# A change to a kernel

A Trainium2 kernel in raw Bass. Each change is traced through the code before it is run; then its result is given, and at the end why.

## The inputs

From the reference program:

~~~python
kernel_name = 'mk_vit_tower_cls_d1_tok_img512_r4_086c2f'
~~~

The reference program's inputs, by name, type and shape:

~~~text
x: float32 [64, 2, 104, 104]
cls_tok: float32 [1, 1, 128]
L0_tok_gamma: float32 [10, 104, 104]
L0_tok_beta: float32 [10, 104, 104]
L0_tok_W: float32 [128, 10, 8, 8]
L0_tok_b: float32 [128]
L0_attn_Wq: float32 [128, 128]
L0_attn_Wk: float32 [128, 128]
L0_attn_Wv: float32 [128, 128]
L0_attn_memory0: float32 [128, 128]
L0_ffn_W: float32 [7, 160, 160]
L0_ffn_b: float32 [7, 160]
~~~

## The kernel

This version passes the check below. Parts that the changes do not touch are left out, as marked.

~~~python
from contextlib import ExitStack
import concourse.bass as bass
from concourse import mybir
F32 = mybir.dt.float32
F32R = mybir.dt.float32r
ALU = mybir.AluOpType
ACT = mybir.ActivationFunctionType
AX = mybir.AxisListType
P = 128
B = 64
E = 128
S = 104
HALF = 4
N = S // (2 * HALF)
PATCHES = N * N
SHIFTS = 5
LR = 0.01
LN_EPS = 1e-5
TOK_EPS = 1e-7
PIXELS = 2 * SHIFTS * S * S
TILES = (PATCHES + 1) // 2
PER_GROUP = 4
GROUPS = (TILES + PER_GROUP - 1) // PER_GROUP
TOKENS = 2 * PER_GROUP
COLS = TOKENS * B
EARLY = 5
LEAD = 2
START = -LEAD * PER_GROUP
CONV_END = 71
ROW_SLOTS = 4
ROW = (N + N + 1) * B
RING = 2 * N
G_SLOTS = 10
VALUE_SLOTS = 8
STATE_SLOTS = 8
H_SLOTS = 5
H2_SLOTS = 6
OUT_SLOTS = 6
PRODUCTS = 3
TERM_ROWS = PRODUCTS * TOKENS * 2
STAT_CHUNKS = [(0, 16), (16, 16), (32, 20), (52, 16), (68, 16), (84, 12), (96, 8)]
STATS = [(0, 4, "mid", 3), (100, 4, "mid", 3), (0, 4, "edge", 2), (100, 4, "edge", 2),
         (4, 48, "edge", 3), (52, 44, "edge", 3), (96, 4, "edge", 3)] + [(4 * q, 4, "mid", 5) for q in range(1, 25)]
WQ, WK, WV, MEM, IDENT, SAME = range(6)
def tokens_of(g):
    return range(TOKENS * g, min(TOKENS * g + TOKENS, PATCHES))
def tiles_of(g):
    return range(PER_GROUP * g, min(PER_GROUP * g + PER_GROUP, TILES))
TOP, BOTTOM = 3, 1
LAST_ROW = N * (N - 1)
# ... lines 51 to 64 left out
def conv_items(g):
    return [(g, s, a, n) for s in range(SHIFTS) for a, n in pieces(g, s)]
LATE_ITEMS = [item for g in range(EARLY, GROUPS) for item in conv_items(g)]
LATE_COST = [n for _, _, _, n in LATE_ITEMS]
FIRST = (2, 2, 1, 1, 1, 1, 1, 1)
def late_item_step(i):
    if i < sum(FIRST):
        return START + next(k for k in range(len(FIRST)) if i < sum(FIRST[:k + 1]))
    return int(sum(LATE_COST[sum(FIRST):i]) / sum(LATE_COST[sum(FIRST):]) * CONV_END)
ITEM_STEPS = [late_item_step(i) for i in range(len(LATE_ITEMS))]
GROUP_STEP = {g: max(st for (gi, _, _, _), st in zip(LATE_ITEMS, ITEM_STEPS) if gi == g) for g in range(EARLY, GROUPS)}
def last_group_of_row(r):
    return (N * r + N - 1) // TOKENS
TAIL = PER_GROUP * (GROUPS - 4)
BACK = 4
def sum_step(t):
    return t - t % PER_GROUP + 1 + t % PER_GROUP // 2
def add_step(g):
    return PER_GROUP * g + 2 * PER_GROUP - 1
def affine_step(g):
    return add_step(g) + 1 + PER_GROUP
def finish_step(t):
    return affine_step(t // PER_GROUP) + 1 + t % PER_GROUP
LAST = GROUPS - 2
LAST_TILES = range(PER_GROUP * LAST, TILES)
EARLY_ROWS = 4
BY_SCALAR = ((2, 4), (3, 4), (4, 3))
BY_VECTOR = ((4, 4),)
ROW_4_TOKENS = {-7: (0, 5), -6: (5, 4), -4: (9, 4)}
EARLY_TOKENS = TOKENS * EARLY
CORNER = 3 * N
def pool_scales(r, s):
    return SHIFTS * (r - 1) + s + 1 - len([at for at in BY_SCALAR + BY_VECTOR if at <= (r, s)])
FIRST_SCALES = (-7, -5, -4, -3, -2)
def scale_step(r, s):
    if r == EARLY_ROWS:
        return FIRST_SCALES[s]
    g = last_group_of_row(r - 2)
    steps = [st for (gi, si, _, _), st in zip(LATE_ITEMS, ITEM_STEPS) if gi == g and si == s]
    return 1 + max(steps)
LATE_SCALES = [(r, s, scale_step(r, s)) for r in range(EARLY_ROWS, N) for s in range(SHIFTS)
               if (r, s) not in BY_SCALAR + BY_VECTOR + ((N - 1, BOTTOM + 1),)]
def tower(nc, x_rows, x_windows, first_offsets, first_gamma, gamma, beta, weight, top_weight, last_row, smalls, bias, owners, cls_tok,
          out, parked):
    with ExitStack() as ctx:
        def sb(name, shape, dtype=F32):
            return ctx.enter_context(nc.sbuf_tensor(name, shape, dtype))
        def pb(name):
            return ctx.enter_context(nc.psum_tensor(name, [P, 512], F32))
        def sem(name):
            return ctx.enter_context(nc.semaphore(name))
# ... lines 116 to 154 left out
        powers = sb("powers", [P, 12])
# ... lines 156 to 163 left out
        var = sb("var", [P, GROUPS + BACK, 2 * PER_GROUP + 1])
        rstd = sb("rstd", [P, GROUPS + BACK, 2 * PER_GROUP + 1])
# ... lines 166 to 173 left out
        h2 = [spare[:, (H_SLOTS + i) * width:(H_SLOTS + i + 1) * width] for i in range(H2_SLOTS)]
# ... lines 175 to 262 left out
        out_done = sem("out_done")
        h2_ready = sem("h2_ready")
        ln2_stats_ready = sem("ln2_stats_ready")
# ... lines 266 to 268 left out
        ln2_affine_ready = sem("ln2_affine_ready")
        result_ready = sem("result_ready")
        last_three_ready = sem("last_three_ready")
        pool_finished = sem("pool_finished")
        out_scaled = sem("out_scaled")
        pool_h2_ready = sem("pool_h2_ready")
        last_stored = sem("last_stored")
        def tile_no(t):
            return t + 2
        def states_to(t):
            return 1 + 2 * (t + 1)
        def gain_of(t):
            return ln2_gain[:, ln2_col(t):ln2_col(t) + 1]
        def shift_of(t):
            return ln2_shift[:, ln2_col(t):ln2_col(t) + 1]
        def out_bank(g):
            return {LAST - 1: turn_ps, LAST: conv_ps[0], LAST + 1: first_ps}.get(g, out_ps)
        def early_bank(g):
            return turn_ps if g == 0 else first_ps if g % 2 else second_ps
        def turn_bank(g):
            return turn_ps if g <= LAST else conv_ps[0]
        def vr_bank(t):
            if t in (1, 3):
                return second_ps
            if t in LAST_TILES[2:]:
                return second_ps if t % 2 else first_ps
            return conv_ps[1] if t >= TAIL + PER_GROUP and t % 2 == 0 else vr_ps
        def rho_of(t):
            return last_rstd[:, t - LAST_TILES[0]:t - LAST_TILES[0] + 1] if t in LAST_TILES else rstd[
                :, t // PER_GROUP, t % PER_GROUP:t % PER_GROUP + 1]
        def high_of(g):
            return last_high[:] if g > LAST else g_high[:, g % 2, 0:len(tiles_of(g)) * E]
        def low_of(g):
            return last_low[:] if g > LAST else g_low[:, g % 2, 0:len(tiles_of(g)) * E]
        def ln2_tiles(g):
            return LAST_TILES if g == LAST else tiles_of(g)
        def ln2_part(buf, g):
            return buf[:, g + BACK, PER_GROUP:PER_GROUP + len(ln2_tiles(g)) + (g == 0)]
        def banks_of(t):
            g = t // PER_GROUP
            if g == LAST - 1:
                return turn_ps, conv_ps[0]
            if g == LAST:
                return conv_ps[1], vr_ps
            return (second_ps, None) if g > LAST else (first_ps, second_ps)
        def ln2_col(t):
            return t if t < PER_GROUP else t + 1
        def ln2_cols(g):
            return ln2_col(ln2_tiles(g)[0]), ln2_col(ln2_tiles(g)[-1]) + (2 if g == 0 else 1)
        def last_cols(part):
            return (ln2_col(LAST_TILES[0]), ln2_col(LAST_TILES[3])) if part == 0 else (ln2_col(LAST_TILES[3]), ln2_col(TILES - 1) + 1)
        def last_part(buf, part):
            at = PER_GROUP + 3 * part
            return buf[:, LAST + BACK, at:at + 3 - part]
        def wait_scaled(eng, s, a, n):
            last = (a + n - 1) // N
            if a // N == 0:
                eng.wait_ge(scaled_first, s + 1)
            if a + n - 1 == CORNER:
                eng.wait_ge(corner_scaled, s + 1)
                last -= 1
            if (last, s) in BY_SCALAR:
                eng.wait_ge(scaled_by_scalar, BY_SCALAR.index((last, s)) + 1)
            elif (last, s) in BY_VECTOR:
                eng.wait_ge(scaled_by_vector, 1)
            elif last > 0:
                eng.wait_ge(scaled_rows, pool_scales(last, s))
        def wait_group(eng, g):
            if g < EARLY:
                eng.wait_ge(g_whole, g + 1)
            else:
                eng.wait_ge(g_ready, g + 1)
        def tile_of(buf, slots, t):
            at = (t % PER_GROUP) * E
            return buf[t // PER_GROUP % slots][:, at:at + E]
        def scale_shift(eng, r, s):
            offsets = (r if s < 3 else r - 1) % ROW_SLOTS
            right = N + (s - 1) % 2
            window = rows[:, r % ROW_SLOTS, 0:N] if s == 0 else rows[:, offsets, right:right + N]
            skip = 1 if r * N == CORNER else 0
            gains = gam_first[:, s] if r == 0 else gam[:, s, r * N + skip:r * N + N]
            if (r, s) == (N - 1, BOTTOM):
                gains = bottom[:, E:E + N]
            at = r % 2 * N
            return eng.tensor_tensor(scaled[:, s, at + skip:at + N], window[:, skip:N],
                                     gains.unsqueeze(2).to_broadcast([P, N - skip, B]), ALU.mult)
        block = ctx.enter_context(nc.Block())
        @block.sync
        def _(sp):
            def load_row(r):
                if r >= ROW_SLOTS:
                    sp.wait_ge(scaled_rows, pool_scales(r - 3, SHIFTS - 1))
                    sp.wait_ge(scaled_by_scalar, len([at for at in BY_SCALAR if at[0] <= r - 3]))
                    if r - 3 >= EARLY_ROWS:
                        sp.wait_ge(scaled_by_vector, 1)
                    if r - 3 >= CORNER // N:
                        sp.wait_ge(corner_scaled, SHIFTS)
                sp.dma_start(rows[:, r % ROW_SLOTS], x_windows[:, r]).then_inc(row_in[r % ROW_SLOTS], 16)
            def load_images(i):
                row, count = STAT_CHUNKS[i]
                sp.dma_start(images[:, row:row + count], x_rows[:, row:row + count]).then_inc(images_in[i], 16)
            def store(g):
                sp.wait_ge(result_ready, g + 1)
                if g in (LAST - 2, LAST - 1):
                    sp.wait_ge(pool_finished, g - LAST + 3)
                count = len(tiles_of(g))
                block_of = result[g % OUT_SLOTS].rearrange("p (k e) -> p k e", e=E)
                for half in range(2):
                    sp.dma_start(out[:, bass.ds(1 + TOKENS * g + half, count, 2)],
                                 block_of[half * B:half * B + B, 0:count]).then_inc(stored[g % OUT_SLOTS], 16)
            sp.dma_start(gam_first[:], first_gamma).then_inc(first_gamma_in, 16)
            sp.dma_start(rows[:, 0, 0:N], x_windows[:, 0, 0:N]).then_inc(row_in[0], 16)
            sp.dma_start(wt[:], weight).then_inc(weight_in, 16)
            sp.dma_start(rows[:, 0, N:2 * N + 1], x_windows[:, 0, N:2 * N + 1]).then_inc(first_right_in, 16)
# ... lines 383 to 411 left out
            for t in range(START, TAIL):
                if t == 0:
                    sp.dma_start(bottom[:], last_row).then_inc(bottom_in, 16)
                while next_row < N and (next_row - 3 < EARLY_ROWS or scale_step(next_row - 3, SHIFTS - 1) < t):
                    load_row(next_row)
                    next_row += 1
                for g in range(GROUPS):
                    if finish_step(PER_GROUP * g + PER_GROUP - 1) + 1 == t:
                        if g == 0:
                            sp.wait_ge(result_ready, 1)
                            sp.dma_start(out[:, 0], cls_result[B:P]).then_inc(cls_stored, 16)
                        store(g)
            for g in range(GROUPS):
                if finish_step(PER_GROUP * g + PER_GROUP - 1) + 1 >= TAIL and g < LAST:
                    store(g)
            sp.wait_ge(result_ready, LAST + 2)
            sp.wait_ge(last_three_ready, 1)
            at = (H_SLOTS + H2_SLOTS + LAST % OUT_SLOTS) * width
            sp.dma_start(out[:, bass.ds(1 + TOKENS * LAST, PER_GROUP + 1, 2)],
                         spare[0:B, at:at + (PER_GROUP + 1) * E].rearrange("p (k e) -> p k e", e=E)).then_inc(last_stored, 16)
            for i in range(OUT_SLOTS):
                sp.wait_ge(stored[i], 32 * len([g for g in range(LAST) if g % OUT_SLOTS == i]))
            sp.wait_ge(cls_stored, 16)
            sp.wait_ge(last_stored, 32)
        @block.tensor
        def _(pe):
            def conv(item):
                g, s, a, n = item
                if s == 0 and a == tokens_of(g)[0] and g >= 2:
                    pe.wait_ge(g_ready, g - 1)
                wait_scaled(pe, s, a, n)
                at, first = (a - tokens_of(g)[0]) * B, s == 0 and a == tokens_of(g)[0]
                held = wt[:, s]
                if s == TOP and a < N:
                    pe.wait_ge(top_in, 16)
                    held = top_wt[:]
# ... lines 448 to 459 left out
            def conv_shifts(g, a, z):
                for item in conv_items(g):
                    if a <= item[1] < z:
                        conv(item)
            def late_conv(t, half):
                share = [i for i, st in enumerate(ITEM_STEPS) if st == t]
                mid = (len(share) + 1) // 2
                for i in share[:mid] if half == 0 else share[mid:]:
                    conv(LATE_ITEMS[i])
            def early(g):
                if g > 2:
                    pe.wait_ge(g_whole, g - 1)
                pe.matmul(early_bank(g)[:, 0:COLS], terms[:, g], own_scales[:], start=True, stop=True).then_inc(early_terms, 1)
            def turn(g):
                wait_group(pe, g)
                if 0 < g <= LAST:
                    pe.wait_ge(h_ready, g)
                for i in range(len(tiles_of(g))):
                    last = pe.transpose(turn_bank(g)[:, i * E:i * E + E], g_t[:, g % G_SLOTS, i * E:i * E + E],
                                        small[:, IDENT])
                last.then_inc(turned, 1)
            def vr(t):
                g, at = t // PER_GROUP, (t % PER_GROUP) * E
                pe.wait_ge(low_ready, g + 1)
                if t == 1:
                    pe.wait_ge(g_whole, EARLY)
                if t in LAST_TILES[2:4]:
                    pe.wait_ge(state_ready, states_to(TAIL + 3))
                else:
                    pe.wait_ge(vr_ready, tile_no(t) - (2 if t >= TAIL + PER_GROUP or 0 < t < PER_GROUP else 1))
                for i, (x, w) in enumerate(((low_of(g), w_high), (high_of(g), w_low), (high_of(g), w_high))):
                    last = pe.matmul(vr_bank(t)[:, 0:2 * E], x[:, at:at + E], w[:], start=(i == 0), stop=(i == 2))
                last.then_inc(vr_done, 1)
            def products(g):
                tiles = tiles_of(g)
                pe.wait_ge(vr_ready, tile_no(tiles[-1]))
                for t in tiles:
                    at, slot = (t % PER_GROUP) * E, t % VALUE_SLOTS
# ... lines 498 to 500 left out
                    if t < TILES - 1:
                        second = pe.matmul(second_bank[:, at:at + E], values[B:P, slot, 0], values[B:P, slot, 1], start=True,
                                           stop=True, skip_group_check=True)
                first.then_inc(first_done, len(tiles))
                if tiles[-1] < TILES - 1:
                    second.then_inc(second_done, len(tiles))
            def reads(g):
                tiles = tiles_of(g)
                for t in tiles:
                    at = (t % PER_GROUP) * E
                    pe.wait_ge(state_ready, min(states_to(t), states_to(TILES - 1) - 1))
                    for half in range(2 if t < TILES - 1 else 1):
                        a = half * B
                        last = pe.matmul(out_bank(g)[a:a + B, at:at + E], g_t[:, g % G_SLOTS, at + a:at + a + B],
                                         state[:, t % STATE_SLOTS, half], start=True, stop=True, skip_group_check=True)
                last.then_inc(out_done, len(tiles))
            def step(t):
                g, i = t // PER_GROUP, t % PER_GROUP
                if t == START:
                    late_conv(t, 0)
                if i == 0 and g + LEAD < GROUPS:
                    turn(g + LEAD)
                if t > START:
                    late_conv(t, 0)
                if t + PER_GROUP >= 0:
                    vr(t + PER_GROUP)
                if t == TAIL - 1:
                    turn(LAST)
                if t in (START + 1, START + 2):
                    early(t - START + 2)
                late_conv(t, 1)
                if i == 0 and g >= 0:
                    if g > 0:
                        pe.wait_ge(state_ready, states_to(t - 1))
                    products(g)
                    if g > 0:
                        pe.wait_ge(h2_ready, tile_no(t - PER_GROUP - 1))
                        reads(g - 1)
            def tail():
# ... lines 540 to 546 left out
                vr(TAIL + 6)
                pe.wait_ge(h2_ready, tile_no(TAIL - PER_GROUP - 1))
                reads(g - 1)
                vr(TAIL + 7)
# ... lines 551 to 555 left out
                vr(TAIL + 11)
                pe.wait_ge(h2_ready, tile_no(TAIL - 1))
                reads(g)
                products(LAST)
# ... lines 560 to 628 left out
        def _(act):
            def group_out(g):
                cols = len(tokens_of(g)) * B
                if g < EARLY:
                    act.wait_ge(conv_step, SHIFTS * (g + 1))
                else:
                    act.wait_ge(group_done, g - EARLY + 1)
                if g >= G_SLOTS:
                    act.wait_ge(out_done, tile_no(tiles_of(g - G_SLOTS)[-1]))
                act.copy(g_t[:, g % G_SLOTS, 0:cols], conv_ps[g % 2][:, 0:cols]).then_inc(g_ready, 1)
            def scale_token(t, s):
                r, j = t // N, t % N
                window = rows[:, r % ROW_SLOTS, j] if s == 0 else rows[
                    :, (r if s < 3 else r - 1) % ROW_SLOTS, N + (s - 1) % 2 + j]
                return act.activation(scaled[:, s, t % RING], window, ACT.Identity, scale=gam[:, s, t:t + 1])
            def scale_here(r, s):
                for j in range(1 if r * N == CORNER else 0, N):
                    last = scale_part(r, s, j)
                last.then_inc(scaled_by_scalar, 1)
            def scale_part(r, s, j):
                act.wait_ge(row_in[r % ROW_SLOTS], 16 * (r // ROW_SLOTS + 1))
                act.wait_ge(gamma_in, 16)
                act.wait_ge(conv_step, SHIFTS * last_group_of_row(r - 2) + s + 1)
                return scale_token(r * N + j, s)
            def high(g):
                wait_group(act, g)
                if 2 <= g <= LAST:
                    act.wait_ge(vr_done, tile_no(tiles_of(g - 2)[-1]))
                act.copy(high_of(g), g_t[:, g % G_SLOTS, 0:len(tiles_of(g)) * E]).then_inc(high_ready, 1)
            def rows_out(g):
                act.wait_ge(turned, g + 1)
                if g >= H_SLOTS:
                    act.wait_ge(h2_ready, tile_no(tiles_of(g - H_SLOTS)[-1]))
                cols = len(tiles_of(g)) * E
                act.activation(h[g % H_SLOTS][:, 0:cols], turn_bank(g)[:, 0:cols], ACT.Identity,
                               scale=moments[:, 4:5]).then_inc(h_ready, 1)
            def values_out(t):
                act.wait_ge(vr_done, tile_no(t))
                act.wait_ge(rho_ready, min(t // PER_GROUP, LAST) + 2)
                act.activation(values[:, t % VALUE_SLOTS].rearrange("p a e -> p (a e)"), vr_bank(t)[:, 0:2 * E], ACT.Identity,
                               scale=rho_of(t)).then_inc(vr_ready, 1)
            def finish(t):
                g = t // PER_GROUP
                act.wait_ge(ln2_affine_ready, LAST + 2 if t in LAST_TILES[3:] else min(g, LAST) + 1)
                if t == tiles_of(g)[0] and g >= OUT_SLOTS:
                    act.wait_ge(stored[g % OUT_SLOTS], 32 * (g // OUT_SLOTS))
                return act.activation(tile_of(result, OUT_SLOTS, t), tile_of(h2, H2_SLOTS, t), ACT.Identity,
                                      scale=gain_of(t), bias=shift_of(t))
            def finish_next(t):
                last = finish(t)
                if t % PER_GROUP == PER_GROUP - 1:
                    last.then_inc(result_ready, 1)
            def out_copy(t):
                g, at = t // PER_GROUP, (t % PER_GROUP) * E
                act.wait_ge(out_done, tile_no(tiles_of(g)[-1]))
                act.activation(tile_of(h2, H2_SLOTS, t), out_bank(g)[:, at:at + E], ACT.Identity,
                               scale=rho_of(t)).then_inc(out_scaled, 1)
            def finish_cls():
                act.wait_ge(ln2_affine_ready, 1)
                act.activation(cls_result[:], cls_h2[:], ACT.Identity, scale=ln2_gain[:, PER_GROUP:PER_GROUP + 1],
                               bias=ln2_shift[:, PER_GROUP:PER_GROUP + 1])
            def step(t):
                g, i = t // PER_GROUP, t % PER_GROUP
                if i == 0 and g + LEAD < GROUPS:
                    high(g + LEAD)
                if t < 0 and i == 0:
                    rows_out(g + LEAD)
                if t + PER_GROUP >= 0:
                    values_out(t + PER_GROUP)
                if t >= 0 and i == 0 and g + LEAD < GROUPS:
                    rows_out(g + LEAD)
                if t in ROW_4_TOKENS:
                    first, count = ROW_4_TOKENS[t]
                    for j in range(first, first + count):
                        last = scale_part(EARLY_ROWS, SHIFTS - 2, j)
                    if first + count == N:
                        last.then_inc(scaled_by_scalar, 1)
                if t == finish_step(0):
                    finish_cls()
                for k in range(TILES):
                    if finish_step(k) == t < TAIL - 2:
                        finish_next(k)
                for done, st in GROUP_STEP.items():
                    if st == t:
                        group_out(done)
            def tail():
# ... lines 715 to 721 left out
                values_out(TAIL + 7)
                finish_next(TAIL - 15)
                values_out(LAST_TILES[0])
                finish_next(TAIL - 14)
                finish_next(TAIL - 13)
                for t in LAST_TILES[1:4]:
                    values_out(t)
                finish_next(TAIL - 12)
                for t in range(TAIL, TAIL + 4):
                    out_copy(t)
                for t in range(TAIL - 11, TAIL - 8):
                    finish_next(t)
                for t in range(TAIL + 4, TAIL + 8):
                    out_copy(t)
                values_out(LAST_TILES[4])
                for t in range(TAIL - 8, TAIL):
                    finish_next(t)
                finish(TAIL)
                finish(TAIL + 1).then_inc(result_ready, 1)
                finish(TAIL + 4)
                finish(TAIL + 5)
                finish(TAIL + 6).then_inc(result_ready, 1)
                act.wait_ge(stored[LAST % OUT_SLOTS], 32 * (LAST // OUT_SLOTS))
                finish(LAST_TILES[0])
                finish(LAST_TILES[1])
                finish(LAST_TILES[4]).then_inc(result_ready, 2)
                act.wait_ge(result_ready, LAST + 2)
                act.wait_ge(last_three_ready, 1)
                act.dma_start(out[:, bass.ds(2 + TOKENS * LAST, PER_GROUP, 2)],
                              result[LAST % OUT_SLOTS].rearrange("p (k e) -> p k e", e=E)[B:P]).then_inc(last_stored, 16)
            act.dma_start(cls_col[:], cls_tok.rearrange("(e o) -> e o", o=1)).then_inc(cls_in, 16)
            act.dma_start(cls_h[B:P], cls_tok.partition_broadcast(B)).then_inc(cls_in, 16)
            act.wait_ge(owners_zero, 1)
            act.dma_start(own[0:TERM_ROWS], owners).then_inc(owners_in, 16)
            act.dma_start(bias_col[:], bias.rearrange("(e o) -> e o", o=1)).then_inc(owners_in, 16)
            act.wait_ge(zeros_ready, 1)
# ... lines 758 to 762 left out
            act.wait_ge(ones_ready, 1)
            act.activation(center[:], small[:, IDENT], ACT.Identity, bias=powers[:, 11:12]).then_inc(centered, 1)
            act.wait_ge(weight_means_ready, 3)
            for i, (w, dst) in enumerate(((WQ, wq_c), (WK, wk_c))):
# ... lines 767 to 809 left out
        def _(dve):
            def whole(g):
                dve.wait_ge(early_terms, g + 1)
                dve.wait_ge(g_ready, g + 1)
                dve.tensor_tensor(g_t[:, g % G_SLOTS], early_bank(g)[:, 0:COLS], g_t[:, g % G_SLOTS],
                                  ALU.add).then_inc(g_whole, 1)
            def ln1_stats_of(t):
                g = t // PER_GROUP
                dve.wait_ge(h_ready, g + 1)
                op = dve.bn_stats(ln1_stats[:, t + 1], tile_of(h, H_SLOTS, t))
                if t == tiles_of(g)[-1]:
                    op.then_inc(ln1_stats_ready, 1)
            def first_state(t):
                dve.wait_ge(first_done, t + 1)
                if t >= STATE_SLOTS:
                    dve.wait_ge(out_done, tile_no(t - STATE_SLOTS))
                dve.wait_ge(state_ready, states_to(t - 1))
                at = (t % PER_GROUP) * E
                dve.tensor_tensor(state[:, t % STATE_SLOTS, 0], banks_of(t)[0][:, at:at + E], state[:, (t - 1) % STATE_SLOTS, 1],
                                  ALU.add).then_inc(state_ready, 1)
            def second_state(t):
                dve.wait_ge(second_done, t + 1)
                dve.wait_ge(state_ready, states_to(t) - 1)
                at = (t % PER_GROUP) * E
                dve.tensor_tensor(state[:, t % STATE_SLOTS, 1], banks_of(t)[1][:, at:at + E], state[:, t % STATE_SLOTS, 0],
                                  ALU.add).then_inc(state_ready, 1)
            def ln1_moments(tiles):
                dve.wait_ge(ln1_stats_ready, tiles[-1] // PER_GROUP + 2)
                for t in tiles:
                    last = dve.bn_aggr(ln1_mv[:, t + 1], ln1_stats[:, t + 1])
                last.then_inc(ln1_mv_ready, 1)
            def ln1_variance(tiles, to):
                a, z = tiles[0] + 1, tiles[-1] + 2
                dve.wait_ge(ln1_mv_ready, min(tiles[0] // PER_GROUP, LAST) + 2)
                dve.tensor_scalar(to, ln1_mv[:, a:z, 1], powers[:, 10:11], moments[:, 3:4], ALU.add,
                                  ALU.mult).then_inc(ln1_var_ready, 1)
            def add_out(t):
                g, at, a = t // PER_GROUP, (t % PER_GROUP) * E, P if t < TILES - 1 else B
                bank = out_bank(g)
                dve.wait_ge(out_done, tile_no(tiles_of(g)[-1]))
                if t % PER_GROUP == 0 and g >= H2_SLOTS:
                    dve.wait_ge(result_ready, g - H2_SLOTS + 1)
                dve.scalar_tensor_tensor(tile_of(h2, H2_SLOTS, t)[0:a], bank[0:a, at:at + E], rho_of(t)[0:a],
                                         tile_of(h, H_SLOTS, t)[0:a], ALU.mult, ALU.add).then_inc(h2_ready, 1)
            def ln2_stats_of(t):
                if TAIL <= t < LAST_TILES[0]:
                    dve.wait_ge(pool_h2_ready, t // PER_GROUP - TAIL // PER_GROUP + 1)
                else:
                    dve.wait_ge(h2_ready, tile_no(t if t < TAIL else t - 2 * PER_GROUP))
                dve.bn_stats(ln2_stats[:, ln2_col(t)], tile_of(h2, H2_SLOTS, t)).then_inc(ln2_stats_ready, 1)
            def finish_here(t):
                return dve.tensor_scalar(tile_of(result, OUT_SLOTS, t), tile_of(h2, H2_SLOTS, t), gain_of(t), shift_of(t),
                                         ALU.mult, ALU.add)
            def add_cls():
                dve.wait_ge(out_done, 1)
                dve.scalar_tensor_tensor(cls_h2[B:P], out_ps[B:P, 0:E], cls_rho[B:P], cls_h[B:P], ALU.mult,
                                         ALU.add).then_inc(h2_ready, 1)
            def cls_stats():
                dve.wait_ge(h2_ready, 1)
                dve.bn_stats(ln2_stats[:, PER_GROUP], cls_h2[:]).then_inc(ln2_stats_ready, 1)
            def group_stats(g):
                for t in tiles_of(g):
                    ln2_stats_of(t)
            def ln2_moments(g, part=0):
                a, z = ln2_cols(g) if g < LAST else last_cols(part)
                dve.wait_ge(ln2_stats_ready, z)
                for c in range(a, z):
                    last = dve.bn_aggr(ln2_mv[:, c], ln2_stats[:, c])
                last.then_inc(ln2_mv_ready, 1)
            def ln2_variance(g, part=0):
                a, z = ln2_cols(g) if g < LAST else last_cols(part)
                dve.wait_ge(ln2_mv_ready, g + 1 + part)
                to = ln2_part(var, g) if g < LAST else last_part(var, part)
                dve.tensor_scalar(to, ln2_mv[:, a:z, 1], LN_EPS, None, ALU.add).then_inc(ln2_var_ready, 1)
            def ln2_affine(g, part=0):
                a, z = ln2_cols(g) if g < LAST else last_cols(part)
                roots = ln2_part(rstd, g) if g < LAST else last_part(rstd, part)
                if g < LAST - BACK:
                    dve.wait_ge(rho_ready, g + BACK + 2)
                else:
                    dve.wait_ge(ln2_rstd_ready, g - (LAST - BACK) + 1 + part)
                dve.scalar_tensor_tensor(ln2_gain[:, a:z], unit[:, 0:z - a], 1.0, roots, ALU.mult, ALU.add)
                dve.scalar_tensor_tensor(ln2_shift[:, a:z], ln2_mv[:, a:z, 0], -1.0, roots, ALU.mult,
                                         ALU.mult).then_inc(ln2_affine_ready, 1)
            def step(t):
                g, i = t // PER_GROUP, t % PER_GROUP
                ahead = g + LEAD
                fresh = [] if ahead >= GROUPS else list(tiles_of(ahead)[0:3] if i == 1 else tiles_of(ahead)[3:] if i == 2 else [])
                for k in range(TILES):
                    if sum_step(k) == t:
                        first_state(k)
                        if fresh:
                            ln1_stats_of(fresh.pop(0))
                        if k < TILES - 1:
                            second_state(k)
                        if fresh:
                            ln1_stats_of(fresh.pop(0))
                for k in fresh:
                    ln1_stats_of(k)
                if t == -3:
                    add_cls()
                if t == -2:
                    cls_stats()
                for k in range(GROUPS):
                    if add_step(k) == t - 1:
                        group_stats(k)
                for k in range(GROUPS):
                    if add_step(k) == t:
                        for m in tiles_of(k):
                            add_out(m)
                for k in range(GROUPS):
                    if add_step(k) == t - 1:
                        ln2_moments(k)
                        ln2_variance(k)
                if i == 2 and ahead < GROUPS:
                    ln1_moments(tiles_of(ahead))
                    ln1_variance(tiles_of(ahead), var[:, ahead, 0:PER_GROUP])
                if t in (START + 1, START + 2):
                    whole(t - START + 2)
                if t == -2:
                    for r, s in BY_VECTOR:
                        dve.wait_ge(row_in[r % ROW_SLOTS], 16 * (r // ROW_SLOTS + 1))
                        dve.wait_ge(gamma_in, 16)
                        dve.wait_ge(conv_step, SHIFTS * last_group_of_row(r - 2) + s + 1)
                        scale_shift(dve, r, s).then_inc(scaled_by_vector, 1)
                for k in range(GROUPS):
                    if affine_step(k) == t:
                        ln2_affine(k)
            def tail():
# ... lines 939 to 959 left out
                for t in range(TAIL - 4, TAIL):
                    add_out(t)
                first_state(TAIL + 4)
                ln2_stats_of(TAIL - 4)
                second_state(TAIL + 4)
                ln2_stats_of(TAIL - 3)
                first_state(TAIL + 5)
                ln2_stats_of(TAIL - 2)
                second_state(TAIL + 5)
                ln2_stats_of(TAIL - 1)
                first_state(TAIL + 6)
                ln2_moments(g - 1)
                second_state(TAIL + 6)
                ln2_variance(g - 1)
                first_state(TAIL + 7)
                second_state(TAIL + 7)
                first_state(LAST_TILES[0])
                second_state(LAST_TILES[0])
                ln2_affine(g - 1)
                first_state(LAST_TILES[1])
                ln2_stats_of(TAIL)
                second_state(LAST_TILES[1])
                ln2_stats_of(TAIL + 1)
                first_state(LAST_TILES[2])
                ln2_stats_of(TAIL + 2)
                second_state(LAST_TILES[2])
                ln2_stats_of(TAIL + 3)
                first_state(LAST_TILES[3])
                ln2_moments(g)
                second_state(LAST_TILES[3])
                ln2_variance(g)
                first_state(LAST_TILES[4])
                group_stats(g + 1)
                ln2_affine(g)
                ln2_moments(g + 1)
                ln2_variance(g + 1)
                for t in LAST_TILES[0:3]:
                    add_out(t)
                for t in LAST_TILES[0:3]:
                    ln2_stats_of(t)
                ln2_affine(g + 1)
                ln2_moments(LAST, 0)
                ln2_variance(LAST, 0)
                for t in LAST_TILES[3:]:
                    add_out(t)
                for t in LAST_TILES[3:]:
                    ln2_stats_of(t)
                ln2_moments(LAST, 1)
                ln2_variance(LAST, 1)
                ln2_affine(LAST, 0)
                dve.wait_ge(ln2_affine_ready, LAST + 1)
                dve.wait_ge(stored[LAST % OUT_SLOTS], 32 * (LAST // OUT_SLOTS))
                finish_here(LAST_TILES[2])
                ln2_affine(LAST, 1)
                dve.wait_ge(ln2_affine_ready, LAST + 2)
                finish_here(LAST_TILES[3]).then_inc(last_three_ready, 1)
            dve.memset(zeros[:], 0.0).then_inc(zeros_ready, 1)
            dve.memset(cls_t[:], 0.0).then_inc(cls_padded, 1)
            dve.memset(cls_h[0:B], 0.0)
            dve.memset(cls_h2[0:B], 0.0)
            dve.memset(scale_cols[:], 0.0).then_inc(scale_cols_zero, 1)
            dve.memset(var[:], 1.0)
            dve.memset(unit, 1.0)
            dve.memset(own[:], 0.0).then_inc(owners_zero, 1)
            dve.memset(powers[:, 10:11], LN_EPS)
            dve.memset(powers[:, 11:12], -1.0 / E).then_inc(ones_ready, 1)
            dve.wait_ge(zeros_ready, 1)
            dve.tensor_copy(picks[:].rearrange("p g k a r -> p (g k a) r"), zeros[0:EARLY_TOKENS, 0:TERM_ROWS].unsqueeze(
# ... lines 1028 to 1048 left out
            dve.wait_ge(ln1_mv_ready, 1)
            dve.tensor_scalar(cls_var[:], ln1_mv[:, 0, 1:2], LN_EPS, None, ALU.add).then_inc(ln1_var_ready, 1)
            dve.wait_ge(picks_ready, 1)
            for kind in range(2):
# ... lines 1053 to 1082 left out
            dve.wait_ge(stats_step, 2)
            dve.tensor_reduce(sums[:, 0:1], stat_tmp[:, 0], AX.X, ALU.add).then_inc(sums_ready, 1)
            dve.tensor_tensor(stat_tmp[:, 1], stats[:, :, 1], stat_tmp[:, 0], ALU.mult).then_inc(stats_step, 1)
            dve.wait_ge(stats_step, 3)
            dve.tensor_tensor(stat_tmp[:, 0], weighted, stat_tmp[:, 1], ALU.add).then_inc(stats_step, 1)
            dve.wait_ge(stats_step, 4)
            dve.tensor_reduce(sums[:, 1:2], stat_tmp[:, 0], AX.X, ALU.add).then_inc(sums_ready, 1)
            both = out_ps[:, 2 * E:2 * E + 2]
            dve.wait_ge(image_sums_done, 1)
# ... lines 1092 to 1117 left out
        def _(pool):
            def scale(r, s):
                if s == 0:
                    pool.wait_ge(row_in[r % ROW_SLOTS], 16 * (r // ROW_SLOTS + 1))
                if r >= 2:
                    pool.wait_ge(conv_step, SHIFTS * last_group_of_row(r - 2) + s + 1)
                if (r, s) == (N - 1, BOTTOM):
                    pool.wait_ge(bottom_in, 16)
                scale_shift(pool, r, s).then_inc(scaled_rows, 2 if (r, s) == (N - 1, BOTTOM) else 1)
            def low(g):
                pool.wait_ge(high_ready, g + 1)
                pool.tensor_tensor(low_of(g), g_t[:, g % G_SLOTS, 0:len(tiles_of(g)) * E], high_of(g),
                                   ALU.subtract).then_inc(low_ready, 1)
            def power(g):
                back, cols = g - BACK, PER_GROUP
                pool.wait_ge(ln1_var_ready, g + 2)
                if back >= 0:
                    pool.wait_ge(ln2_var_ready, back + 1)
                    cols = 2 * PER_GROUP + (back == 0)
                pool.tensor_tensor(rstd[:, g, 0:cols], var[:, g, 0:cols], powers[:, 0:cols], ALU.pow).then_inc(rho_ready, 1)
            def add_outs(g):
                pool.wait_ge(out_scaled, tiles_of(g)[-1] - TAIL + 1)
                pool.tensor_tensor(h2[g % H2_SLOTS], h2[g % H2_SLOTS], h[g % H_SLOTS], ALU.add).then_inc(pool_h2_ready, 1)
            def finish_here(t):
                g = t // PER_GROUP
                pool.wait_ge(ln2_affine_ready, g + 1)
                pool.wait_ge(stored[g % OUT_SLOTS], 32 * (g // OUT_SLOTS))
                return pool.tensor_scalar(tile_of(result, OUT_SLOTS, t), tile_of(h2, H2_SLOTS, t), gain_of(t), shift_of(t),
                                          ALU.mult, ALU.add)
            def ln2_power(g):
                pool.wait_ge(ln2_var_ready, g + 1)
                pool.tensor_tensor(ln2_part(rstd, g), ln2_part(var, g), powers[:, 0:PER_GROUP],
                                   ALU.pow).then_inc(ln2_rstd_ready, 1)
            def last_power(part):
                pool.wait_ge(ln2_var_ready, LAST + 1 + part)
                pool.tensor_tensor(last_part(rstd, part), last_part(var, part), powers[:, 0:3 - part],
                                   ALU.pow).then_inc(ln2_rstd_ready, 1)
            def step(t):
                g, i = t // PER_GROUP, t % PER_GROUP
                if i == 0 and g + LEAD < GROUPS:
                    low(g + LEAD)
                if i == 3 and g + LEAD < GROUPS:
                    power(g + LEAD)
                for r, s, st in LATE_SCALES:
                    if st == t:
                        scale(r, s)
            def tail():
                ln2_power(LAST - 4)
                low(LAST)
                pool.wait_ge(ln1_var_ready, LAST + 2)
                pool.tensor_tensor(last_rstd[:], last_var[:], powers[:, 0:PER_GROUP + 1], ALU.pow).then_inc(rho_ready, 1)
                low(LAST + 1)
                ln2_power(LAST - 3)
                add_outs(TAIL // PER_GROUP)
                add_outs(TAIL // PER_GROUP + 1)
                ln2_power(LAST - 2)
                ln2_power(LAST - 1)
                finish_here(TAIL + 2)
                finish_here(TAIL + 3).then_inc(pool_finished, 1)
                last_power(0)
                finish_here(TAIL + 7).then_inc(pool_finished, 1)
                last_power(1)
            pool.memset(powers[:, 0:9], -0.5)
            pool.memset(powers[:, 9:10], 0.5).then_inc(consts_ready, 1)
            for a, z in ((0, 2), (2, 4), (4, 5), (5, 6), (6, 7), (7, len(STATS))):
                _, n_rows, cols, w = STATS[a]
                count = n_rows * (S - 2 * HALF if cols == "mid" else 2 * HALF)
                pool.memset(stat_w[:, 0, 2 * a:2 * z], float(w * count // 2))
                last = pool.memset(stat_w[:, 1, 2 * a:2 * z], float(w))
            last.then_inc(consts_ready, 1)
            pool.wait_ge(gamma_in, 16)
            for r in range(1, EARLY_ROWS):
                for s in range(SHIFTS):
                    if r == 2 and s == 0:
                        pool.wait_ge(consts_ready, 2)
                        pool.wait_ge(ln1_var_ready, 1)
                        pool.tensor_tensor(cls_rho[:], cls_var[:], powers[:, 0:1], ALU.pow).then_inc(rho_ready, 1)
                    if r == EARLY_ROWS - 1 and s == 1:
                        pool.wait_ge(image_var_ready, 1)
                        pool.tensor_tensor(moments[:, 4:6], moments[:, 3:4].to_broadcast([P, 2]), powers[:, 8:10],
                                           ALU.pow).then_inc(image_power_ready, 1)
                    if (r, s) not in BY_SCALAR:
# ... lines 1200 to 1203 left out
def kernel(x, cls_tok, L0_tok_gamma, L0_tok_beta, L0_tok_W, L0_tok_b, L0_attn_Wq, L0_attn_Wk, L0_attn_Wv,
# ... lines 1205 to 1208 left out
    def windows(a):
        m = a.shape[0]
        a = a.reshape(m, 2, N, 2, HALF, N, 2, HALF)
        return a.transpose(3, 6, 1, 4, 7, 0, 2, 5).reshape(P, m, N, N)
# ... lines 1213 to 1234 left out
    arrays = {
# ... lines 1236 to 1246 left out
        "owners": np.tile(np.repeat(np.eye(TOKENS, dtype=np.float32), 2, axis=0), (PRODUCTS, 1)),
# ... lines 1248 to 1251 left out
    for name, a in arrays.items():
        in_map[name] = np.ascontiguousarray(a)
        args.append(nc.dram_tensor(name, in_map[name].shape, F32, kind="ExternalInput").ap())
    args.append(nc.dram_tensor("out", (B, PATCHES + 1, E), F32, kind="ExternalOutput").ap())
    args.append(nc.dram_tensor("parked", (PATCHES, 2, 2, E), F32, kind="Internal").ap())
# ... lines 1257 to 1259 left out
~~~

## The check

Each version is built for the chip and then run in the instruction-level simulator with its race detector on. The run must end, and the outputs must be finite and agree with the reference within bounds. A version can fail by a data race, a semaphore race, a deadlock, NaN or inf, wrong values, a read of memory that it has not written, or a refusal by the build. The simulator fills memory that was never written with NaN and refuses most reads of bytes that still belong to an earlier tile.

## Change 1, to the kernel above

~~~diff
--- before.py
+++ after.py
@@ -87,6 +87,7 @@
     return affine_step(t // PER_GROUP) + 1 + t % PER_GROUP
 LAST = GROUPS - 2
 LAST_TILES = range(PER_GROUP * LAST, TILES)
+BY_POOL = LAST - 4
 EARLY_ROWS = 4
 BY_SCALAR = ((2, 4), (3, 4), (4, 3))
 BY_VECTOR = ((4, 4),)
@@ -316,10 +317,10 @@
         def ln2_cols(g):
             return ln2_col(ln2_tiles(g)[0]), ln2_col(ln2_tiles(g)[-1]) + (2 if g == 0 else 1)
         def last_cols(part):
-            return (ln2_col(LAST_TILES[0]), ln2_col(LAST_TILES[3])) if part == 0 else (ln2_col(LAST_TILES[3]), ln2_col(TILES - 1) + 1)
+            return (ln2_col(LAST_TILES[0]), ln2_col(LAST_TILES[3])) if part == 1 else (ln2_col(LAST_TILES[3]), ln2_col(TILES - 1) + 1)
         def last_part(buf, part):
-            at = PER_GROUP + 3 * part
-            return buf[:, LAST + BACK, at:at + 3 - part]
+            at = PER_GROUP + 3 * (1 - part)
+            return buf[:, LAST + BACK, at:at + 2 + part]
         def wait_scaled(eng, s, a, n):
             last = (a + n - 1) // N
             if a // N == 0:
@@ -368,9 +369,10 @@
                 row, count = STAT_CHUNKS[i]
                 sp.dma_start(images[:, row:row + count], x_rows[:, row:row + count]).then_inc(images_in[i], 16)
             def store(g):
-                sp.wait_ge(result_ready, g + 1)
-                if g in (LAST - 2, LAST - 1):
-                    sp.wait_ge(pool_finished, g - LAST + 3)
+                if g != BY_POOL:
+                    sp.wait_ge(result_ready, g + 1 if g < BY_POOL else g)
+                if g in (BY_POOL, LAST - 1):
+                    sp.wait_ge(pool_finished, 1 if g == BY_POOL else 2)
                 count = len(tiles_of(g))
                 block_of = result[g % OUT_SLOTS].rearrange("p (k e) -> p k e", e=E)
                 for half in range(2):
@@ -424,7 +426,7 @@
             for g in range(GROUPS):
                 if finish_step(PER_GROUP * g + PER_GROUP - 1) + 1 >= TAIL and g < LAST:
                     store(g)
-            sp.wait_ge(result_ready, LAST + 2)
+            sp.wait_ge(result_ready, LAST + 1)
             sp.wait_ge(last_three_ready, 1)
             at = (H_SLOTS + H2_SLOTS + LAST % OUT_SLOTS) * width
             sp.dma_start(out[:, bass.ds(1 + TOKENS * LAST, PER_GROUP + 1, 2)],
@@ -669,7 +671,7 @@
                                scale=rho_of(t)).then_inc(vr_ready, 1)
             def finish(t):
                 g = t // PER_GROUP
-                act.wait_ge(ln2_affine_ready, LAST + 2 if t in LAST_TILES[3:] else min(g, LAST) + 1)
+                act.wait_ge(ln2_affine_ready, LAST + 2 if t in LAST_TILES[0:3] else min(g, LAST) + 1)
                 if t == tiles_of(g)[0] and g >= OUT_SLOTS:
                     act.wait_ge(stored[g % OUT_SLOTS], 32 * (g // OUT_SLOTS))
                 return act.activation(tile_of(result, OUT_SLOTS, t), tile_of(h2, H2_SLOTS, t), ACT.Identity,
@@ -734,18 +736,18 @@
                 for t in range(TAIL + 4, TAIL + 8):
                     out_copy(t)
                 values_out(LAST_TILES[4])
-                for t in range(TAIL - 8, TAIL):
+                for t in range(TAIL - 4, TAIL):
                     finish_next(t)
-                finish(TAIL)
-                finish(TAIL + 1).then_inc(result_ready, 1)
+                for t in LAST_TILES[0:3]:
+                    out_copy(t)
+                for t in range(TAIL, TAIL + 4):
+                    finish_next(t)
                 finish(TAIL + 4)
-                finish(TAIL + 5)
-                finish(TAIL + 6).then_inc(result_ready, 1)
+                finish(TAIL + 5).then_inc(result_ready, 1)
                 act.wait_ge(stored[LAST % OUT_SLOTS], 32 * (LAST // OUT_SLOTS))
-                finish(LAST_TILES[0])
-                finish(LAST_TILES[1])
-                finish(LAST_TILES[4]).then_inc(result_ready, 2)
-                act.wait_ge(result_ready, LAST + 2)
+                finish(LAST_TILES[4])
+                finish(LAST_TILES[0]).then_inc(result_ready, 2)
+                act.wait_ge(result_ready, LAST + 1)
                 act.wait_ge(last_three_ready, 1)
                 act.dma_start(out[:, bass.ds(2 + TOKENS * LAST, PER_GROUP, 2)],
                               result[LAST % OUT_SLOTS].rearrange("p (k e) -> p k e", e=E)[B:P]).then_inc(last_stored, 16)
@@ -847,15 +849,15 @@
                 g, at, a = t // PER_GROUP, (t % PER_GROUP) * E, P if t < TILES - 1 else B
                 bank = out_bank(g)
                 dve.wait_ge(out_done, tile_no(tiles_of(g)[-1]))
-                if t % PER_GROUP == 0 and g >= H2_SLOTS:
+                if (t % PER_GROUP == 0 or t == LAST_TILES[3]) and g >= H2_SLOTS:
                     dve.wait_ge(result_ready, g - H2_SLOTS + 1)
                 dve.scalar_tensor_tensor(tile_of(h2, H2_SLOTS, t)[0:a], bank[0:a, at:at + E], rho_of(t)[0:a],
                                          tile_of(h, H_SLOTS, t)[0:a], ALU.mult, ALU.add).then_inc(h2_ready, 1)
             def ln2_stats_of(t):
-                if TAIL <= t < LAST_TILES[0]:
+                if TAIL <= t < LAST_TILES[3]:
                     dve.wait_ge(pool_h2_ready, t // PER_GROUP - TAIL // PER_GROUP + 1)
                 else:
-                    dve.wait_ge(h2_ready, tile_no(t if t < TAIL else t - 2 * PER_GROUP))
+                    dve.wait_ge(h2_ready, tile_no(t if t < TAIL else t - (LAST_TILES[3] - TAIL)))
                 dve.bn_stats(ln2_stats[:, ln2_col(t)], tile_of(h2, H2_SLOTS, t)).then_inc(ln2_stats_ready, 1)
             def finish_here(t):
                 return dve.tensor_scalar(tile_of(result, OUT_SLOTS, t), tile_of(h2, H2_SLOTS, t), gain_of(t), shift_of(t),
@@ -872,7 +874,7 @@
                     ln2_stats_of(t)
             def ln2_moments(g, part=0):
                 a, z = ln2_cols(g) if g < LAST else last_cols(part)
-                dve.wait_ge(ln2_stats_ready, z)
+                dve.wait_ge(ln2_stats_ready, z if g < LAST else ln2_col(LAST_TILES[0]) + (2 if part == 0 else len(LAST_TILES)))
                 for c in range(a, z):
                     last = dve.bn_aggr(ln2_mv[:, c], ln2_stats[:, c])
                 last.then_inc(ln2_mv_ready, 1)
@@ -977,42 +979,41 @@
                 second_state(LAST_TILES[0])
                 ln2_affine(g - 1)
                 first_state(LAST_TILES[1])
+                second_state(LAST_TILES[1])
+                first_state(LAST_TILES[2])
                 ln2_stats_of(TAIL)
-                second_state(LAST_TILES[1])
+                second_state(LAST_TILES[2])
                 ln2_stats_of(TAIL + 1)
-                first_state(LAST_TILES[2])
+                first_state(LAST_TILES[3])
                 ln2_stats_of(TAIL + 2)
-                second_state(LAST_TILES[2])
+                second_state(LAST_TILES[3])
                 ln2_stats_of(TAIL + 3)
-                first_state(LAST_TILES[3])
+                first_state(LAST_TILES[4])
                 ln2_moments(g)
-                second_state(LAST_TILES[3])
                 ln2_variance(g)
-                first_state(LAST_TILES[4])
                 group_stats(g + 1)
                 ln2_affine(g)
                 ln2_moments(g + 1)
                 ln2_variance(g + 1)
-                for t in LAST_TILES[0:3]:
-                    add_out(t)
-                for t in LAST_TILES[0:3]:
-                    ln2_stats_of(t)
-                ln2_affine(g + 1)
-                ln2_moments(LAST, 0)
-                ln2_variance(LAST, 0)
                 for t in LAST_TILES[3:]:
                     add_out(t)
                 for t in LAST_TILES[3:]:
                     ln2_stats_of(t)
+                ln2_moments(LAST, 0)
+                ln2_variance(LAST, 0)
+                for t in LAST_TILES[0:3]:
+                    ln2_stats_of(t)
                 ln2_moments(LAST, 1)
                 ln2_variance(LAST, 1)
+                ln2_affine(g + 1)
                 ln2_affine(LAST, 0)
                 dve.wait_ge(ln2_affine_ready, LAST + 1)
                 dve.wait_ge(stored[LAST % OUT_SLOTS], 32 * (LAST // OUT_SLOTS))
-                finish_here(LAST_TILES[2])
+                finish_here(LAST_TILES[3])
                 ln2_affine(LAST, 1)
                 dve.wait_ge(ln2_affine_ready, LAST + 2)
-                finish_here(LAST_TILES[3]).then_inc(last_three_ready, 1)
+                finish_here(LAST_TILES[2])
+                finish_here(LAST_TILES[1]).then_inc(last_three_ready, 1)
             dve.memset(zeros[:], 0.0).then_inc(zeros_ready, 1)
             dve.memset(cls_t[:], 0.0).then_inc(cls_padded, 1)
             dve.memset(cls_h[0:B], 0.0)
@@ -1136,8 +1137,10 @@
                     cols = 2 * PER_GROUP + (back == 0)
                 pool.tensor_tensor(rstd[:, g, 0:cols], var[:, g, 0:cols], powers[:, 0:cols], ALU.pow).then_inc(rho_ready, 1)
             def add_outs(g):
-                pool.wait_ge(out_scaled, tiles_of(g)[-1] - TAIL + 1)
-                pool.tensor_tensor(h2[g % H2_SLOTS], h2[g % H2_SLOTS], h[g % H_SLOTS], ALU.add).then_inc(pool_h2_ready, 1)
+                cols = (len(tiles_of(g)) if g < LAST else 3) * E
+                pool.wait_ge(out_scaled, PER_GROUP * g + cols // E - TAIL)
+                pool.tensor_tensor(h2[g % H2_SLOTS][:, 0:cols], h2[g % H2_SLOTS][:, 0:cols], h[g % H_SLOTS][:, 0:cols],
+                                   ALU.add).then_inc(pool_h2_ready, 1)
             def finish_here(t):
                 g = t // PER_GROUP
                 pool.wait_ge(ln2_affine_ready, g + 1)
@@ -1150,7 +1153,7 @@
                                    ALU.pow).then_inc(ln2_rstd_ready, 1)
             def last_power(part):
                 pool.wait_ge(ln2_var_ready, LAST + 1 + part)
-                pool.tensor_tensor(last_part(rstd, part), last_part(var, part), powers[:, 0:3 - part],
+                pool.tensor_tensor(last_part(rstd, part), last_part(var, part), powers[:, 0:2 + part],
                                    ALU.pow).then_inc(ln2_rstd_ready, 1)
             def step(t):
                 g, i = t // PER_GROUP, t % PER_GROUP
@@ -1167,16 +1170,19 @@
                 pool.wait_ge(ln1_var_ready, LAST + 2)
                 pool.tensor_tensor(last_rstd[:], last_var[:], powers[:, 0:PER_GROUP + 1], ALU.pow).then_inc(rho_ready, 1)
                 low(LAST + 1)
+                for t in tiles_of(BY_POOL):
+                    last = finish_here(t)
+                last.then_inc(pool_finished, 1)
                 ln2_power(LAST - 3)
                 add_outs(TAIL // PER_GROUP)
                 add_outs(TAIL // PER_GROUP + 1)
                 ln2_power(LAST - 2)
+                add_outs(LAST)
                 ln2_power(LAST - 1)
-                finish_here(TAIL + 2)
-                finish_here(TAIL + 3).then_inc(pool_finished, 1)
                 last_power(0)
+                last_power(1)
+                finish_here(TAIL + 6)
                 finish_here(TAIL + 7).then_inc(pool_finished, 1)
-                last_power(1)
             pool.memset(powers[:, 0:9], -0.5)
             pool.memset(powers[:, 9:10], 0.5).then_inc(consts_ready, 1)
             for a, z in ((0, 2), (2, 4), (4, 5), (5, 6), (6, 7), (7, len(STATS))):
~~~

### Trace

1. Hunks in order.
- `BY_POOL = LAST - 4` is new.
- `last_cols` and `last_part` swap the two halves of the last five tiles (`ln2_*`, `var`, `rstd`).
- `store` and the final SP wait get new `result_ready` and `pool_finished` values.
- ACT `finish` changes its affine wait.
- The ACT tail drops group `BY_POOL`, copies three last tiles out of PSUM, and takes on all of group 18.
- DVE `add_out`, `ln2_stats_of` and `ln2_moments` get new waits.
- The DVE tail is reordered.
- Pool `add_outs` takes a partial width, and `last_power` takes new widths.
- The Pool tail finishes group `BY_POOL`, adds `add_outs(LAST)`, and finishes tiles 78 and 79.

2. Constants. N=13, PATCHES=169, TILES=85, GROUPS=22, LAST=20, TAIL=72, BY_POOL=16. LAST_TILES is 80..84. Groups 18 and 19 hold tiles 72..79, and group 21 holds only tile 84.

3. Halves. Part 0 takes columns `ln2_col(83)`=84 to 86, two wide. Part 1 takes 81 to 84, three wide. `last_part` gives 7:9 for part 0 and 4:7 for part 1, inside the width of 9 and disjoint. `powers[:, 0:2 + part]` is 2 and 3 wide. Every shape matches.

4. Does `result_ready` still count correctly? Groups 0..15 give 16. `finish_next(71)` gives 17, `finish_next(75)` gives 18, `finish(TAIL + 5)` gives 19, and the last increment of 2 gives 21 = LAST+1. Stores 0..15 wait for g+1. Stores 17, 18 and 19 wait for 17, 18 and 19. Store 16 waits for `pool_finished` 1, and store 19 also for 2. Pool increments once after tile 67 and once at tile 79. Tiles 76 and 77 are ACT's and 78 and 79 are Pool's, so group 19 is complete.

5. Does `add_out` reuse an `h2` slot safely? Tile 83 lies in slot 20%6=2, last held by group 14. The added condition makes it wait for `result_ready` 15, which group 14's finish supplies. Tile 84 lies in slot 3, held by group 15, and waits for 16. That value comes from group 15 and does not depend on Pool's group 16. ACT's copies of 80..82 overwrite slot 2 after ACT's own finishes of 56..59. The Trainium skill gives ACT as strict FIFO. Each of those finishes had waited on the affine that follows DVE's statistics. Covered against DVE's statistics.

6. Pool's group 16. `finish_here(64)` waits for `ln2_affine_ready` 17 and `stored[4]` 64, which groups 4 and 10 supply. `ln2_affine(16)` needs `ln2_rstd_ready` 1, and `ln2_power(16)` is issued first in Pool's tail. The DVE call for group 16 has affine step 76, so it must be among the left-out tail lines before the printed `ln2_affine(g - 1)`. The Pool items now queued behind the wait start with `ln2_power(17)` and the adds, and the printed DVE lines need those only from `ln2_affine(17)` onward. No printed cycle.

7. `add_outs(20)` waits for 80+3-72=11. `out_scaled` gets 8 from tiles 72..79 and 3 from 80..82. Groups 18 and 19 still wait for 4 and 8. It reads `h[0]` columns 0:384, written by `rows_out(20)`; Pool has already waited for `ln1_var_ready` 22, which follows the statistics of that `h`. It writes columns 0:384 of slot 2, while DVE's tile 83 writes 384:512. No overlap. `out_copy` scales by `last_rstd`, and ACT has passed `rho_ready` 22 in `values_out(80)`.

8. Statistics. Tiles 80..82 wait for `pool_h2_ready` 3. Tile 83 waits for `tile_no(72)`=74 and tile 84 for 75. The class row and tiles 0..71 give 73, and the two remaining adds give 74 and 75. `ln2_moments(LAST, 0)` waits for 81+2=83, where 81 covers groups up to 19 and the class row, and tiles 83 and 84 make 83. Part 1 waits for 86. The moment and variance counts reach 21 and 22. `ln2_rstd_ready` reaches 5 and 6, as `ln2_affine` asks.

9. Is there a cycle in the tail? DVE's statistics of 80..82 need `add_outs(20)`, which needs `ln2_power(18)`; that variance is earlier on DVE. It also needs ACT's copies, which sit behind finishes of 68..71, needing affine 18, issued after `second_state(80)`. `out_done` 85 needs states up to 83, all issued before. ACT's group 18 then needs affine 19, and DVE issues `ln2_affine(18)` before the waits on 80..82. Its root precedes `add_outs(20)` on Pool. Pool's `ln2_power(19)` and `last_power` need variances that DVE issues without needing those roots. The later finishes need affines 20, 21 and 22, issued in that order. No loop appears. The moved state additions keep their own `state_ready` waits, and `first_state(84)` needs `out_done` 78 from group 19's reads, which do not depend on the moved statistics. PE tail lines are partly left out.

10. Final results. ACT finishes 84 after affine 21 (part 0 holds column 85) and `stored[3]` 96, then 80 after affine 22 and `stored[2]` 96. DVE finishes 83 after 21, then 82 and 81 after 22. All five tiles are written once. The final DMAs wait for 21 and `last_three_ready`. Pool-written `h2` reaches DVE by `pool_h2_ready` 3, and ACT through affine 22.

11. PSUM. `out_bank(20)` is `conv_ps[0]`. ACT now reads columns 0:384 there and DVE's `add_out(83)` reads 384:512. Both wait for `out_done` 85, and no printed line orders one against the other. The Trainium skill says that two engines reading one bank and quadrant at once raise a collision on silicon. The reads touch disjoint bytes and neither is a write, so there is no ordinary data race.
Do they meet in time? ACT reads after four finishes. DVE comes to tile 83 only after Pool's 512-column adds for groups 18 and 19, four statistics, an affine, moments and a variance. The overlap is possible but not forced. This remains open as a risk.

12. Weighing. The counts, slots, shapes and waits all agree, and every new reader has an ordered writer. The riskiest new access to data is `add_outs(LAST)`, closed by `out_scaled` 11 and `ln1_var_ready` 22. The only remaining fault candidate is the shared read of `conv_ps[0]`, which could be reported as a bank conflict. With two disjoint reads and no write, a pass is the likelier outcome.

Verdict before the run: it passes the check (chance of passing: 70 in 100).

### Result

The version failed with a data race.

~~~text
PsumBankConflict: PSUM bank conflict (core 0): DVE READ(conv0) and the earlier Activation READ(conv0) both use PSUM bank 0, partitions 0-31, and nothing orders them: the earlier instruction is Activation instruction #295 and engine DVE is only synchronized with Activation instructions through #288.
Prior Instruction I-2633 : ACT Activation wait:S[out_done]>=85 out=[dt.float32@images_set+3840:[[10816, 128], [1, 128]]] in=[dt.float32@conv0_set+256:[[512, 128], [1, 128]], 0, dt.float32@last_rstd_set+2:[[5, 128], [1, 1]], 0] func=ActivationFunctionType.Identity  update:S[out_scaled]++1
Current Instruction I-4211 : DVE TensorScalarPtr wait:S[result_ready]>=15 out=[dt.float32@images_set+3968:[[10816, 128], [1, 128]]] in=[dt.float32@conv0_set+384:[[512, 128], [1, 128]], dt.float32@last_rstd_set+3:[[5, 128], [1, 1]], dt.float32@images_set+384:[[10816, 128], [1, 128]]] op0=AluOpType.mult reverse0=False op1=AluOpType.add reverse1=False apply_transpose=False is_tensor_scalar_addr=False is_scalar_tensor_tensor=True is_tensor_tensor_scan=False negate_second_output=False  update:S[h2_ready]++1
~~~

## Trying a fix

Step 11 found this fault. DVE I-4211 is `add_out(83)` on `conv0_set+384`, ordered only through Activation #288; I-2633, #295, is `out_copy(82)` on `conv0_set+256`. DVE must wait for `out_scaled` 83-72=11, the count ACT's third last-group copy supplies.

~~~diff
--- before.py
+++ after.py
@@ -996,4 +996,5 @@
                 ln2_moments(g + 1)
                 ln2_variance(g + 1)
+                dve.wait_ge(out_scaled, LAST_TILES[3] - TAIL)
                 for t in LAST_TILES[3:]:
                     add_out(t)
~~~

The wait puts all three ACT reads of `conv_ps[0]` before DVE's read; tile 84 reads `first_ps`. The risk is a deadlock, but ACT's copies need only `out_done` 85 and the finishes of 68 to 71, whose affine 18 DVE issues before the new wait. `out_scaled` ends at 11, so no later increment disturbs it. A hidden fault in the reordered tail or its left-out lines remains possible. Chance of passing: 87 in 100.

The patched version passed the check.

The run confirms that the patched version passes; the patched version was not run on a chip. The wait cures the fault but gives up overlap: `add_out(84)`, on `first_ps`, waits too. "DVE must wait" names one direction: ACT waiting for `h2_ready` 74 before its three copies would also order them, untested. "need only `out_done` 85 and the finishes" is false: `values_out(84)`, ahead in ACT's queue, needs `vr_done` 86.

## Why change 1 failed

The deciding rule, as the message applies it, is that accesses by two engines to one PSUM bank and quadrant must be ordered, reads included. The Trainium skill's PSUM page reports collisions for ScalarE and VectorE reads even at disjoint columns, with mostly wrong data for the colliding readers, so on a chip these reads could return wrong values whenever they overlap. Before the change, DVE alone drained group 20's output from this bank.

The trace in hindsight. Step 11 reached the place and then misjudged it. It wrote that "no printed line orders one against the other" and cited the collision rule, but went on to ask "Do they meet in time?" and left it "open as a risk". Step 12 then chose a pass because of "two disjoint reads and no write".

That assumed the checker needs an actual overlap or a write. The result counts the bank conflict as a data race on the ground that "nothing orders them". The missing order was therefore already the failure, on any timing.

Walking DVE's printed waits before `add_out(83)` would have confirmed it: `pool_h2_ready` 2 brings knowledge of only eight `out_scaled` copies, while the copy of tile 82 is the eleventh. The wait for `first_done` 85 in `first_state(84)` adds, through PE's wait for `vr_ready` 86, only `values_out(84)`, which is still ahead of the three copies in ACT's queue. Step 12's statement that "the counts, slots, shapes and waits all agree" is false for that missing wait. The counts in steps 3, 4, 7 and 8 hold on recount.

To carry over. When a change moves part of a PSUM bank's evacuation to a second engine, look for a semaphore that orders the two engines' accesses in each bank and quadrant. Two reads of disjoint columns still conflict, and an estimate of timing closes nothing.
